# A change to a kernel

A Trainium2 kernel in Tile. Each change is traced through the code before it is run; then its result is given, and at the end why.

## The inputs

The reference program's inputs, by name, type and shape:

~~~text
L0_attn_x: float32 [16, 256, 128]
L0_attn_W_qkv: float32 [128, 384]
L0_attn_ln_gamma: float32 [8]
L0_attn_ln_beta: float32 [8]
L0_attn_W_proj: float32 [128, 128]
L0_attn_b_proj: float32 [128]
L0_ffn_Wqkv: float32 [6, 128, 3072]
L0_ffn_q_scale: float32 [6, 64]
L0_ffn_k_scale: float32 [6, 64]
L0_ffn_Wo: float32 [6, 1024, 128]
L0_ffn_ln_g: float32 [6, 128]
L0_ffn_ln_b: float32 [6, 128]
L0_ffn_W1: float32 [6, 128, 682]
L0_ffn_b1: float32 [6, 682]
L0_ffn_W2: float32 [6, 341, 128]
L0_ffn_b2: float32 [6, 128]
~~~

## The kernel

This version passes the check below. Parts that the changes do not touch are left out, as marked.

~~~python
from contextlib import ExitStack
import numpy as np
import concourse.bass as bass
import concourse.tile as tile
from concourse import mybir
from concourse.masks import make_identity
from concourse._compat import with_exitstack
F32 = mybir.dt.float32
FR = mybir.dt.float32r
HP = mybir.dt.float16
BF = mybir.dt.bfloat16
AF = mybir.ActivationFunctionType
ALU = mybir.AluOpType
AX = mybir.AxisListType
PSUM = bass.MemoryType.PSUM
DEPTH = 6
LAYERS = 6
WB = 2
NV = 3
NK, NQ = 2, 3
LAG_S, LAG_A, LAG_W = 1, 2, 4
OFF_S, OFF_A, OFF_W, OFF_F = -0.5, 0.3, 0.5, 0.0
LOAD_AT = 9
LASTG = 1
TAIL = True
LASTA, LASTS = 1, 1
SPLIT = (3, 1, 1, 2, 1)
SPLIT0 = (2, 2, 2, 1, 1)
USE = dict(p=0, s=1, a=2, v=3, t=3, w=1, f=4)
LQ0, LH0, LS0, LO0, LN0 = 2, 4, 6, 7, 9
F0 = (0.3, 0.3, 0.6, 0.4, 0.6, 0.3)
NB = 16
NG = 4
GB = 4
H = 16
EPS = 1e-5
CHUNKS = ((0, 128), (128, 128), (256, 85))
QPRE = 2.0
KPRE = 4.0
MAXK = 16.0
MASK = 32768.0
PK = 192
VPRE = 16.0
WOPRE = 64.0
@with_exitstack
def kernel_body(
# ... lines 47 to 63 left out
    b2,
    tabs,
    selk,
    selq,
    edges,
    gk,
    out,
):
    nc = tc.nc
    V, S, G, T = nc.vector, nc.scalar, nc.gpsimd, nc.tensor
    dma = nc.sync.dma_start
    const = ctx.enter_context(tc.tile_pool(name="const", bufs=1))
    dpool = ctx.enter_context(tc.tile_pool(name="dram", bufs=1, space=bass.MemoryType.DRAM))
    ident = const.tile([128, 128], F32, name="ident")
    make_identity(nc, ident)
    onesm = const.tile([128, 128], F32, name="onesm")
    G.memset(onesm, 1.0 / 128.0)
    center = const.tile([128, 128], F32, name="center")
    V.tensor_tensor(center, ident, onesm, ALU.subtract)
    epst = const.tile([128, 1], F32, name="epst")
    G.memset(epst, EPS)
    tiny = const.tile([128, 1], F32, name="tiny")
    G.memset(tiny, 1e-36)
    gkt = const.tile([128, 1], F32, name="gkt")
    dma(gkt, gk)
    xg = [const.tile([128, GB, 257], F32, name=f"xg{g}") for g in range(NG)]
    for g in range(NG):
        G.memset(xg[g][64:128, :, 0:1], 0.0)
    r1d = [dpool.tile([128, 8, 128], F32, name=f"r1d{g}") for g in range(NG)]
    edge = const.tile([128, 144], HP, name="edge")
    dma(edge, edges)
    wpool = ctx.enter_context(tc.tile_pool(name="wpool", bufs=1))
    w2t = wpool.tile([128, 3, 128], F32, name="w2t")
    G.memset(w2t, 0.0)
    b1t = wpool.tile([128, 2, 3], F32, name="b1t")
    G.memset(b1t, 0.0)
    w1hl = wpool.tile([128, 2, 2, 384], FR, name="w1hl")
    wohl = wpool.tile([128, 2, 8, 128], HP, name="wohl")
    b2t = wpool.tile([128, 1], F32, name="b2t")
    wq = [wpool.tile([128, 2, 512], FR, name=f"wqkv{n}") for n in range(6)]
    tqs = {}
    def load_qkv(i, n):
        raw = wpool.tile([128, 512], F32, name="wraw", bufs=2)
        dma(raw, wqkv[i][:, n * 512 : n * 512 + 512])
        V.tensor_copy(wq[n][:, 0], raw)
        G.tensor_tensor(wq[n][:, 1], raw, wq[n][:, 0].bitcast(F32), ALU.subtract)
    def load_tq(i):
        tq = wpool.tile([128, 2, 2, 2, 2, 32], F32, name="tq", bufs=2)
        raw = wpool.tile([128, 512], F32, name="wraw", bufs=2)
        tab = raw.rearrange("p (s j f g d) -> p s j f g d", s=2, j=2, f=2, g=2)
        dma(tab, tabs)
        raw = wpool.tile([128, 512], F32, name="wraw", bufs=2)
        for s, src in ((0, qsc), (1, ksc)):
            rep = raw[:, s * 64 : s * 64 + 64]
            dma(rep, src[i].partition_broadcast(128))
            for pt in range(2):
                V.tensor_tensor(
                    tq[:, s, pt],
                    tab[:, s, pt],
                    rep.rearrange("p (f o d) -> p f o d", f=2, o=1).to_broadcast([128, 2, 2, 32]),
                    ALU.mult,
                )
        tqs[i] = tq
    def load_wo(i):
        for hb in range(2):
            rawf = wpool.tile([128, 4, 128], F32, name="wraw", bufs=2)
            dma(rawf, wo[i][:, hb * 4 : hb * 4 + 4])
            S.activation(wohl[:, 0, hb * 4 : hb * 4 + 4], rawf, AF.Copy, scale=WOPRE)
            V.scalar_tensor_tensor(
                wohl[:, 1, hb * 4 : hb * 4 + 4], rawf, WOPRE, wohl[:, 0, hb * 4 : hb * 4 + 4], ALU.mult, ALU.subtract
            )
    def column(dst, src):
        dma(dst, src.rearrange("(f o) -> f o", o=1))
    def load_w1(i, bank):
        gb = wpool.tile([128, 2], F32, name="gb", bufs=1)
        column(gb[:, 0:1], lng[i])
        column(gb[:, 1:2], lnb[i])
        for t in range(2):
            raw = wpool.tile([128, 512], F32, name="wraw", bufs=2)
# ... lines 143 to 158 left out
    def load_w2(i):
        for n, (a, k) in enumerate(CHUNKS):
            dma(w2t[0:k, n], w2[i][a : a + k])
        column(b2t, b2[i])
    S.preload_act_table_set("natural_log_exp_and_others")
    def merge(parts):
        todo = []
        for off, n, gen in parts:
            for c in range(n):
                todo.append(((c + off) / n, len(todo), gen))
        for _, _, gen in sorted(todo, key=lambda e: e[:2]):
            next(gen, None)
    def first_attention(p1, p2, p3, pqp, psp0, pop, pyp, ptp=None):
        ptp = ptp or pyp
        def rsqrt(dst, src, scale):
# ... lines 174 to 178 left out
            a = p3.tile([128, n], F32, name=f"rqa{n}")
            b = p3.tile([128, n], F32, name=f"rqb{n}")
# ... lines 181 to 187 left out
        def row_stats(xt, pre):
            mu = p3.tile([128, 4], F32, name=f"{pre}mu")
            rs = p3.tile([128, 4], F32, name=f"{pre}rs")
            sq = p3.tile([128, 128], F32, name="sq0")
            for t in range(4):
                S.activation(sq, xt[:, t], AF.Copy, scale=-1.0 / 128.0, accum_out=mu[:, t : t + 1])
            for t in range(4):
                S.activation(sq, xt[:, t], AF.Square, bias=mu[:, t : t + 1], accum_out=rs[:, t : t + 1])
            rsqrt(rs, rs, 1.0 / 128.0)
            return mu, rs
        U = {}
        class Unit:
            pass
        def load_x(u):
            e = U[u] = Unit()
            e.xt = p3.tile([128, 4, 128], F32, name="xt", bufs=5)
            dma(e.xt, x_in[2 * u : 2 * u + 2].rearrange("b (j t) c -> t (b j) c", j=2))
        w0r = p1.tile([128, 384], F32, name="w0r", bufs=1)
        load_x(0)
        dma(w0r, w0)
        wp = p3.tile([128, 2, 128], F32, name="wp", bufs=1)
        for c in range(2):
            dma(wp[c * 64 : c * 64 + 64], wp0)
        gam = p1.tile([128, 8], F32, name="gam", bufs=1)
        bet = p1.tile([128, 8], F32, name="bet", bufs=1)
        bpt = p3.tile([128, 128], F32, name="bpt", bufs=1)
# ... lines 214 to 216 left out
        pm = pqp.tile([128, 512], F32, name="pq")
# ... lines 218 to 220 left out
        wm = p1.tile([128, 32], F32, name="wm", bufs=1)
# ... lines 222 to 224 left out
        w0hl = p1.tile([128, 2, 384], FR, name="w0hl", bufs=1)
# ... lines 226 to 228 left out
        v0 = [p3.tile([128, 2, 8, 18], HP, name=f"v0_{t}", bufs=1) for t in range(NV0)]
# ... lines 230 to 232 left out
        def stage_load(u):
# ... lines 234 to 237 left out
            e.rv = p1.tile([128, 4], F32, name="rv")
            V.tensor_scalar(e.rv, e.rs, VPRE, None, ALU.mult)
            yield
            e.xnt = p1.tile([128, 2, 4, 128], FR, name="xnt")
            pt = ptp.tile([128, 4, 128], F32, name="pt" if ptp is not pyp else "py")
# ... lines 243 to 248 left out
        def stage_qkv(u):
            e = U[u]
            e.qk = p1.tile([128, 4, 256], F32, name="qk")
            for t in range(4):
                pq = pqp.tile([128, 512], F32, name="pq")
# ... lines 254 to 263 left out
            sq = p1.tile([128, 128, 8], F32, name="sqk")
            S.activation(sq, qk3, AF.Square)
            sm = p1.tile([128, 128], F32, name="sm")
# ... lines 267 to 272 left out
        def stage_heads(u):
            e = U[u]
            e.hl = []
            for s in range(2):
                src = e.qk[:, :, s * 128 : s * 128 + 128].rearrange("p t (h d) -> p t h d", d=8)
                hl = p1.tile([128, 4, 16, 4, 8], HP, name=f"hl{s}")
# ... lines 279 to 286 left out
                tr = p2.tile([128, 4, 4, 128], HP, name=f"tr{s}")
# ... lines 288 to 292 left out
        def stage_soft(u, n2):
            e = U[u]
            p0 = p2.tile([128, 2, 8, 128], F32, name="p0")
            for n in range(2):
                t = 2 * n2 + n
                for jj in range(2):
                    ps = psp0.tile([128, 4, 2, 64], F32, name="ps")
# ... lines 300 to 311 left out
                    nm = p2.tile([128, 8], F32, name="nm0", bufs=4)
# ... lines 313 to 322 left out
            for n in range(2):
                pf = p0[:, n]
                S.activation(pf, pf, AF.Exp)
                ph = p2.tile([128, 2, 8, 128], HP, name="ph")
                S.copy(ph[:, 0], pf)
                G.tensor_tensor(ph[:, 1], pf, ph[:, 0], ALU.subtract)
                e.pt[n] = p3.tile([128, 16, 128], HP, name="pt0", bufs=3)
                nc.sync.dma_start_transpose(e.pt[n], ph.rearrange("p l m k -> p (l m k)"))
                yield
        def stage_out(u, n2):
            e = U[u]
            for n in range(2):
# ... lines 335 to 337 left out
                o0 = p3.tile([128, 2, 8, 8], F32, name="o0")
                for c in range(2):
                    r = slice(64 * c, 64 * c + 64)
                    po = pop.tile([128, 8, 18], F32, name="po")
# ... lines 342 to 345 left out
                    rc = p3.tile([128, 8], F32, name="rc0")
# ... lines 347 to 356 left out
                py = pyp.tile([128, 512], F32, name="py")
                T.transpose(py[:, 0:128], o0.rearrange("p c a b -> p (c a b)"), ident)
                ot0 = p3.tile([128, 128], F32, name="ot0")
                S.copy(ot0, py[:, 0:128])
                py = pyp.tile([128, 512], F32, name="py")
# ... lines 362 to 373 left out
        def stage_norm(u):
# ... lines 375 to 378 left out
            xn = p3.tile([128, 4, 128], F32, name="xn")
# ... lines 380 to 383 left out
            pt = ptp.tile([128, 4, 128], F32, name="pt" if ptp is not pyp else "py")
# ... lines 385 to 390 left out
        NU = 8
        for k in range(2 * NU + LN0):
# ... lines 393 to 407 left out
            if LAYERS and k == LOAD_AT + 7:
                load_tq(0)
                load_wo(0)
                load_w1(0, lambda: pqp.tile([128, 512], F32, name="pq"))
                load_w2(0)
    def layernorm_half(sq, dst, src, bank):
        pm = bank()
        n = src.shape[1]
        T.matmul(pm.rearrange("p (b t) -> p b t", b=n), center, src, start=True, stop=True)
        S.activation(sq, pm, AF.Square)
        pm = bank()
        T.matmul(pm, onesm, sq, start=True, stop=True)
        S.activation(sq, pm, AF.Ln, bias=epst)
        S.activation(sq, sq, AF.Exp, scale=-0.5)
        V.tensor_tensor(
            dst.rearrange("p (b t) -> p b t", b=n), src, sq.rearrange("p (b t) -> p b t", b=n), ALU.mult
        )
    with ExitStack() as st:
        fas = [st.enter_context(tc.tile_pool(name=f"fa{n}", bufs=2)) for n in range(3)]
        fps = [
            st.enter_context(tc.tile_pool(name=f"fp{n}", bufs=k, space=PSUM)) for n, k in enumerate(SPLIT0)
        ]
        first_attention(*fas, *fps)
    banks = [ctx.enter_context(tc.tile_pool(name=f"bank{n}", bufs=k, space=PSUM)) for n, k in enumerate(SPLIT)]
    def bank(kind):
        n = USE[kind]
        return banks[n].tile([128, 512], F32, name=f"bank{n}")
    front = ctx.enter_context(tc.tile_pool(name="front", bufs=WB))
    keep = ctx.enter_context(tc.tile_pool(name="keep", bufs=1))
    hold = ctx.enter_context(tc.tile_pool(name="hold", bufs=1))
    work = ctx.enter_context(tc.tile_pool(name="work", bufs=WB))
    kas = [keep.tile([128, H * 160 + 32], HP, name=f"kas{n}") for n in range(NV)]
    for n in range(NV):
        G.memset(kas[n][:, 0 : H * 160].rearrange("p (h k) -> p h k", k=160)[:, :, 128:160], 0.0)
        G.memset(kas[n][:, H * 160 :], 0.0)
    vbs = [keep.tile([128, H, 65], F32, name=f"vb{n}") for n in range(NV)]
    for n in range(NV):
        G.memset(vbs[n][:, :, 64:65], 1.0 / VPRE)
    kms = [keep.tile([128, H * PK + 32], HP, name=f"kms{n}") for n in range(NK)]
    qms = [hold.tile([128, H, 128], HP, name=f"qms{n}") for n in range(NQ)]
    for n in range(NK):
        G.memset(kms[n][:, H * PK :], 0.0)
    def fill(n):
        if n < NK:
            dma(
                kms[n][64:128, 0 : H * PK].rearrange("p (h k) -> p h k", k=PK),
                selk.unsqueeze(1).to_broadcast([64, H, PK]),
            )
        if n < NQ:
            dma(qms[n][64:128], selq.unsqueeze(1).to_broadcast([64, H, 128]))
    tiles = {}
    total = LAYERS * 32
    class Tl:
        pass
    def stage_x(t):
        i, r = divmod(t, 32)
        g, r = divmod(r, 8)
        b, j = divmod(r, 2)
        d = tiles[t] = Tl()
        d.t, d.i, d.g, d.b, d.j = t, i, g, b, j
        if j == 0:
            xhl = front.tile([128, 2, 2, 4, 32], FR, name="xhl", bufs=2)
            xb = xg[g][:, b, 0:256].rearrange("p (j w t) -> p j w t", j=2, w=4)[:, :, ::-1]
            S.copy(xhl[:, 0], xb)
            V.tensor_tensor(xhl[:, 1], xb, xhl[:, 0].bitcast(F32), ALU.subtract)
            d.xhl = xhl.rearrange("p a j s t -> p a j (s t)")
        else:
            d.xhl = tiles[t - 1].xhl
    def project(d, n):
        pp = bank("p")
        for q, (a, c) in enumerate(((0, 0), (0, 1), (1, 0))):
            T.matmul(pp, d.xhl[:, a, d.j], wq[n][:, c], start=(q == 0), stop=(q == 2))
        if d.t % 32 == 31 and d.i + 1 < LAYERS:
            load_qkv(d.i + 1, n)
        return pp
    def stage_p(t):
        d = tiles[t]
        tq = tqs[d.i]
        d.qt = front.tile([128, H, 128], HP, name="qt", bufs=3)
        d.km, d.qm = kms[t % NK], qms[t % NQ]
        d.ka = kas[t % NV]
        d.kat = d.ka[:, 0 : H * 160].rearrange("p (h k) -> p h k", k=160)
        for s in (1, 0):
            r = front.tile([128, 16], F32, name="r", bufs=3)
            mcs = []
            for hb in range(2):
                pp = project(d, 2 * s + hb)
                p4 = pp.rearrange("p (h f d) -> p h f d", f=2, d=32)
                prod = front.tile([128, 8, 2, 2, 32], F32, name="mc", bufs=2)
                V.tensor_tensor(
                    prod,
                    p4.unsqueeze(3).to_broadcast([128, 8, 2, 2, 32]),
                    tq[:, s, d.j].unsqueeze(1).to_broadcast([128, 8, 2, 2, 32]),
                    ALU.mult,
                )
                mc = front.tile([128, 8, 64], F32, name="sum", bufs=5)
                m2 = prod.rearrange("p h f g d -> p h f (g d)")
                sq = front.tile([128, 8, 64], F32, name="sq")
                S.activation(sq, pp.rearrange("p (h d) -> p h d", d=64), AF.Square)
                V.tensor_reduce(r[:, hb * 8 : hb * 8 + 8], sq, AX.X, ALU.add)
                (V if t % 2 and s and hb == 0 else G).tensor_tensor(mc, m2[:, :, 0], m2[:, :, 1], ALU.add)
                mcs.append(mc)
                if hb == 0:
                    yield
            S.activation(r, r, AF.Ln, bias=tiny)
            S.activation(r, r, AF.Exp, scale=-0.5)
            G.tensor_scalar(r, r, 1e12, None, ALU.min)
            for hb in range(2):
                mc = mcs[hb]
                rb = r[:, hb * 8 : hb * 8 + 8]
                G.tensor_tensor(mc, mc, rb.unsqueeze(2).to_broadcast([128, 8, 64]), ALU.mult)
                hl = front.tile([128, 8, 2, 64], HP, name="hl", bufs=4)
                hi, lo = hl[:, :, 1 - s], hl[:, :, s]
                S.copy(hi, mc)
                G.tensor_tensor(lo, mc, hi, ALU.subtract)
                hs = slice(hb * 8, hb * 8 + 8)
                dst = d.kat[:, hs, 0:128] if s else d.qt[:, hs]
                nc.sync.dma_start_transpose(dst, hl.rearrange("p h a d -> p (h a d)"))
            yield
        d.vb = vbs[t % NV]
        for hb in range(2):
            pp = project(d, 4 + hb)
            S.copy(d.vb[:, hb * 8 : hb * 8 + 8, 0:64], pp.rearrange("p (h d) -> p h d", d=64))
            if hb:
                if d.j:
                    p = tiles[t - 1]
                    V.tensor_scalar(d.kat[:, :, 128:160], p.kat[:, :, 0:32], gkt, None, ALU.mult)
            yield
    def spans(d, u):
        if u == 0:
            return 0, 96
        return 64, (96 if d.j else 64)
    def stage_s(t):
        d = tiles[t]
        nm = work.tile([128, 2, 8], F32, name="nm", bufs=3)
        dma(d.qm[0:64], d.qt[64:128])
        km = d.km[0:64, 0 : H * PK].rearrange("p (h k) -> p h k", k=PK)
        for u in range(2):
            dma(km[:, :, 96 * u : 96 * u + 96], d.kat[0:64, :, 64 * u : 64 * u + 96])
        kb = d.km[0:127, 0 : H * PK].rearrange("p (h w k) -> p h w k", w=6, k=32)
        for u in range(2):
            ps = bank("p" if t >= total - LASTS else "s").rearrange("p (m q) -> p m q", q=64)
            for m in range(8):
                for a in range(2):
                    for w in range(2):
                        h, r0, c0 = 2 * m + a, 64 * a + 32 * w, 64 * u + 32 * w
                        keys = kb[:, h, 3 * u + w : 3 * u + w + 2]
                        if c0 == 96 and d.j == 0:
                            keys = keys[:, 0:1].to_broadcast([127, 2, 32])
                        T.matmul(
                            ps[r0 : r0 + 32, m].rearrange("p (w k) -> p w k", w=2),
                            d.qm[0:127, h, c0 : c0 + 32],
                            keys,
                            start=True,
                            stop=True,
                        )
            V.tensor_reduce(nm[:, u], ps, AX.X, ALU.max, negate=True)
            yield
        d.va = work.tile([128, H, 65], F32, name="va", bufs=2)
        dma(d.va[0:64], d.vb[64:128])
        if d.j:
            dma(d.va[64:96], tiles[t - 1].vb[0:32])
        pm = bank("t")[0:16, 0:128]
        T.transpose(pm, nm.rearrange("p c m -> p (c m)"), ident)
        mr = work.tile([16, 2, 64], HP, name="mr", bufs=2)
        S.activation(mr, pm.rearrange("p (a q) -> p a q", a=2), AF.Copy, scale=1.0 / MAXK)
        for u in range(2):
            dma(
                d.qm[127:128].rearrange("p (m a) q -> p m a q", a=2)[:, :, :, 64 * u : 64 * u + 64],
                mr[8 * u : 8 * u + 8],
            )
        yield
    def stage_a(t):
        d = tiles[t]
        ohl = work.tile([128, 2, 2, 8, 64], HP, name="ohl", bufs=2)
        pts, ofs = {}, {}
        def scores(u, a):
            k0, rows = spans(d, u)
            if a == 0:
                pts[u] = work.tile([96, 2, 8, 64], F32, name="pt", bufs=2)
            pa = bank("p" if t >= total - LASTA else "a").rearrange("p (m q) -> p m q", q=64)
            for f in range(2):
                for m in range(8):
                    h = 2 * m + a
                    c0 = (h * PK + 96 * u, h * 160 + k0)[f]
                    w = (d.km, d.ka)[f][:, c0 : c0 + 128]
                    q = (d.qm, d.qt)[f][:, h, u * 64 : u * 64 + 64]
                    T.matmul(pa[:, m], w, q, start=(f == 0 and m == 0), stop=False)
            T.matmul(
                pa[:, :, 0:64:63],
                edge[:, 0:128],
                edge[:, 128:144].rearrange("p (m q) -> p m q", q=2),
                start=False,
                stop=True,
            )
            S.activation(pts[u][:rows, a], pa[:rows], AF.Exp)
        def values(u, mb):
            _, rows = spans(d, u)
            vv = d.va if u else d.vb
            po = bank("v")[:, 0:260].rearrange("p (m d) -> p m d", d=65)
            for m in range(4):
                for a in range(2):
                    mm = mb * 4 + m
                    T.matmul(
                        po[64 * a : 64 * a + 64, m],
                        pts[u][:rows, a, mm],
                        vv[:rows, mm * 2 + a],
                        start=True,
                        stop=True,
                    )
            rc = work.tile([128, 4], F32, name="rc", bufs=4)
            V.reciprocal(rc, po[:, :, 64])
            if mb == 0:
                ofs[u] = work.tile([128, 8, 64], F32, name="of", bufs=2)
            of = ofs[u][:, mb * 4 : mb * 4 + 4]
            V.tensor_tensor(of, po[:, :, 0:64], rc.unsqueeze(2).to_broadcast([128, 4, 64]), ALU.mult)
            if mb == 1:
                S.copy(ohl[:, 0, u], ofs[u])
                V.tensor_tensor(ohl[:, 1, u], ofs[u], ohl[:, 0, u], ALU.subtract)
        for f, *p in (
            (scores, 0, 0),
            (scores, 0, 1),
            (scores, 1, 0),
            (values, 0, 0),
            (scores, 1, 1),
            (values, 0, 1),
            (values, 1, 0),
            (values, 1, 1),
        ):
            f(*p)
            if (f, *p) == (values, 1, 1):
                d.ot = work.tile([128, 2, 2, 4, 128], HP, name="ot", bufs=2)
                nc.sync.dma_start_transpose(
                    d.ot.rearrange("p l c m q -> p (l c m) q"), ohl.rearrange("p l c m d -> p (l c m d)")
                )
            yield
    def stage_w(t):
        d = tiles[t]
        py = bank("w")
        n = 0
        for pq in range(4):
            for hp in range(2):
                for l, e in ((0, 0), (0, 1), (1, 0)):
                    T.matmul(
                        py[:, 0:128].rearrange("p (c q) -> p c q", c=2),
                        wohl[:, e, pq * 2 + hp],
                        d.ot[:, l, :, pq, hp * 64 : hp * 64 + 64],
                        start=(n == 0),
                        stop=(n == 23),
                    )
                    n += 1
        yv = py[:, 0:128].rearrange("p (s t) -> p s t", t=32)
        for a in range(2):
            r = slice(64 * a, 64 * a + 64)
            c0 = 128 * d.j + a
            xv = xg[d.g][r, d.b, c0 : c0 + 128].rearrange("p (w t) -> p w t", t=32)[:, ::-1]
            V.scalar_tensor_tensor(xv, yv[r], 1.0 / (VPRE * WOPRE), xv, ALU.mult, ALU.add)
        if t % 32 == 31 and d.i + 1 < LAYERS:
            load_wo(d.i + 1)
        yield
    def emit_out(b, nb):
        g, k = divmod(b, GB)
        n = 2 * nb
        pool, name, bufs = (front, "sum", 5) if b >= NB - 2 else (work, "of", 2)
        r1 = pool.tile([128, 4, 128], F32, name=name, bufs=bufs)[:, 0:n]
        dma(r1, r1d[g][:, 2 * k : 2 * k + n])
        pool, name, bufs = (front, "sum", 5) if b >= NB - 2 else (work, "gt", 1)
        yt = pool.tile([128, 12 if name == "gt" else 4, 128], F32, name=name, bufs=bufs)[:, 0:n]
        for a in range(2):
            r = slice(64 * a, 64 * a + 64)
            pm = bank("p")[:, 0:256].rearrange("p (t c) -> p t c", c=64)[:, 0:n]
            for t in range(n):
                c0 = t % 2 * 128 + a
                T.transpose(pm[:, t], xg[g][r, k + t // 2, c0 : c0 + 128], ident[r, r])
            V.tensor_tensor(yt[:, :, r], pm, r1[:, :, r], ALU.add)
        dma(out[b : b + nb].rearrange("b (j t) c -> t (b j) c", j=2), yt)
    def stage_f(i, b, nb):
        last = i == LAYERS - 1
        final = b + nb == NB
        w = 256 * nb
        turn = []
        def psum():
            kind = "f"
            if last and b == NB - 1:
                turn.append(0)
                kind = "asf"[len(turn) % 3]
            elif last and b >= NB - 2 * LASTG:
                kind = "p"
            return bank(kind)[:, 0:w]
        g, k = divmod(b, GB)
        if last and b == NB - 1:
            xhl = front.tile([128, 2, 512], FR, name="mc", bufs=2)[:, :, 0:w]
            xf = front.tile([128, 512], F32, name="sum", bufs=5)[:, 0:w]
        else:
            xhl = work.tile([128, 2, 512], FR, name="xnhl", bufs=1)[:, :, 0:w]
            xf = None
        gt = work.tile([128, 3, 512], F32, name="gt", bufs=1)[:, :, 0:w]
        if xf is None:
# ... lines 706 to 710 left out
        def proj(t, n):
            pm = psum()
            for q, (a, c) in enumerate(((0, 0), (0, 1), (1, 0))):
                T.matmul(pm, w1hl[:, c, t, n * 128 : n * 128 + 128], xhl[:, a], start=(q == 0), stop=(q == 2))
            return pm
# ... lines 716 to 733 left out
        pm = psum()
# ... lines 735 to 747 left out
    for t in range(total + LAG_W + 8 if LAYERS else 0):
        if t == 0:
            stage_x(0)
        fill(t)
        if t + 1 < total:
            if (t + 1) % 32 == 0:
                load_tq((t + 1) // 32)
            stage_x(t + 1)
        parts = []
        if t < total:
            parts.append((0.0, 6, stage_p(t)))
        if 0 <= t - LAG_S < total:
            parts.append((OFF_S, 3, stage_s(t - LAG_S)))
        if 0 <= t - LAG_A < total:
            parts.append((OFF_A, 8, stage_a(t - LAG_A)))
        if 0 <= t - LAG_W < total:
            parts.append((OFF_W, 1, stage_w(t - LAG_W)))
        f = t - LAG_W - 4
        if TAIL and f == total - 6:
            parts.append((OFF_F, 8, stage_f(LAYERS - 1, NB - 2, 1)))
        if TAIL and f == total - 4:
            ffn = stage_f(LAYERS - 1, NB - 1, 1)
# ... lines 770 to 777 left out
def _constants():
    f = np.float32
    half = np.arange(0, 64, 2, dtype=f)
    inv_freq = (f(1.0) / np.power(f(10000.0), (half / f(64)).astype(f))).astype(f)
    t = np.arange(256, dtype=f)
    ang = (t[:, None] * inv_freq[None, :]).astype(f)
    cos = np.cos(ang.astype(np.float64))
    sin = np.sin(ang.astype(np.float64))
    base = ((half + f(0.4 * 64)) / f(1.4 * 64)).astype(f).astype(np.float64)
    power = ((t - 128) / 16).astype(np.float64)
    scale = base[None, :] ** power[:, None]
    e = np.rint(4 * np.log2(base))
    tabs = np.zeros((128, 2, 2, 2, 2, 32), f)
    order = np.concatenate([np.arange(32 * w, 32 * w + 32) for w in (3, 2, 1, 0)])
    for pt in range(2):
        rows = pt * 128 + order
        fr = 2.0 ** (e if pt == 0 else -e)
        for s in range(2):
            m = scale[rows] * fr * QPRE if s == 0 else KPRE / (scale[rows] * fr)
            tabs[:, s, pt, 0, 0] = tabs[:, s, pt, 1, 1] = cos[rows] * m
            tabs[:, s, pt, 0, 1] = sin[rows] * m
            tabs[:, s, pt, 1, 0] = -sin[rows] * m
    gk = np.tile((2.0 ** (2 * e)).astype(f), 4)[:, None]
    r = np.arange(32)[:, None]
    kk = np.arange(32)[None, :]
    gt, lt = kk > r, kk < r
    al, no = np.ones((32, 32), bool), np.zeros((32, 32), bool)
    even = np.concatenate([gt, lt, al, gt, lt, al], 1)
    odd = np.concatenate([al, gt, lt, al, gt, lt], 1)
    both = even[0:1] & odd[31:32]
    rows = np.concatenate([even[1:31], odd[1:31], both, even[31:32], odd[0:1]])
    selk = np.zeros((64, PK), np.float16)
    selk[:63] = np.where(rows, -MASK, 0.0)
    selk[63] = MAXK
    selq = np.zeros((64, 128), np.float16)
    for w in range(4):
        for q in range(32):
            if w % 2:
                row = 62 if q == 0 else 60 if q == 31 else 29 + q
            else:
                row = 60 if q == 0 else 61 if q == 31 else q - 1
            selq[row, 32 * w + q] = MASK
    edges = np.zeros((128, 144), np.float16)
    edges[0, 95] = edges[1, 0] = -MASK
    edges[0, 128::2] = edges[1, 129::2] = MASK
    return {"tabs": tabs, "selk": selk, "selq": selq, "edges": edges, "gk": gk}
_INS = [
# ... lines 825 to 841 left out
_OUTS = [((16, 256, 128), "float32")]
def kernel(**inputs):
# ... lines 844 to 847 left out
    def add(name, a):
        a = np.ascontiguousarray(a)
        arrays[name] = a
        args.append(nc.dram_tensor(name, a.shape, mybir.dt.from_np(a.dtype), kind="ExternalInput").ap())
    for name in _INS:
        a = np.asarray(inputs[name])
        if name == "L0_attn_W_proj":
            a = a.reshape(8, 2, 8, 128).transpose(0, 2, 1, 3).reshape(64, 2, 128)
        if name == "L0_ffn_Wo":
            a = a.reshape(DEPTH, 4, 2, 2, 64, 128).transpose(0, 2, 4, 1, 3, 5).reshape(DEPTH, 128, 8, 128)
        add(f"in_{name}_dram", a)
    for name, a in _constants().items():
        add(f"const_{name}_dram", a)
    for i, (shape, dtype) in enumerate(_OUTS):
        dt = mybir.dt.from_np(np.dtype(dtype))
        args.append(nc.dram_tensor(f"out_{i}_dram", shape, dt, kind="ExternalOutput").ap())
# ... lines 864 to 869 left out
~~~

## The check

Each version is built for the chip and then run in the instruction-level simulator with its race detector on. The run must end, and the outputs must be finite and agree with the reference within bounds. A version can fail by a data race, a semaphore race, a deadlock, NaN or inf, wrong values, a read of memory that it has not written, or a refusal by the build. The simulator fills memory that was never written with NaN and refuses most reads of bytes that still belong to an earlier tile. Tile gives a tile its slot at its first write; tiles of one tag take their slots in the order in which the code first writes them, while other ready work may be reordered; a deadlock over slots is found when the kernel is built.

## Change 1, to the kernel above

~~~diff
--- before.py
+++ after.py
@@ -17,16 +17,15 @@
 LAYERS = 6
 WB = 2
 NV = 3
-NK, NQ = 2, 3
-LAG_S, LAG_A, LAG_W = 1, 2, 4
-OFF_S, OFF_A, OFF_W, OFF_F = -0.5, 0.3, 0.5, 0.0
+NSUM = 8
+LAG_T, LAG_S, LAG_V, LAG_W = 1, 1, 2, 4
+OFF_T, OFF_S, OFF_V, OFF_W, OFF_F = -2.5, 1.0, 0.3, 0.5, 0.0
 LOAD_AT = 9
 LASTG = 1
 TAIL = True
-LASTA, LASTS = 1, 1
-SPLIT = (3, 1, 1, 2, 1)
+SPLIT = (2, 1, 2, 2, 1)
 SPLIT0 = (2, 2, 2, 1, 1)
-USE = dict(p=0, s=1, a=2, v=3, t=3, w=1, f=4)
+USE = dict(p=0, t=1, s=2, v=3, w=4, f=4)
 LQ0, LH0, LS0, LO0, LN0 = 2, 4, 6, 7, 9
 F0 = (0.3, 0.3, 0.6, 0.4, 0.6, 0.3)
 NB = 16
@@ -37,9 +36,7 @@
 CHUNKS = ((0, 128), (128, 128), (256, 85))
 QPRE = 2.0
 KPRE = 4.0
-MAXK = 16.0
-MASK = 32768.0
-PK = 192
+MASK = 1e30
 VPRE = 16.0
 WOPRE = 64.0
 @with_exitstack
@@ -63,10 +60,7 @@
     w2,
     b2,
     tabs,
-    selk,
-    selq,
-    edges,
-    gk,
+    masks,
     out,
 ):
     nc = tc.nc
@@ -84,14 +78,10 @@
     G.memset(epst, EPS)
     tiny = const.tile([128, 1], F32, name="tiny")
     G.memset(tiny, 1e-36)
-    gkt = const.tile([128, 1], F32, name="gkt")
-    dma(gkt, gk)
     xg = [const.tile([128, GB, 257], F32, name=f"xg{g}") for g in range(NG)]
     for g in range(NG):
         G.memset(xg[g][64:128, :, 0:1], 0.0)
     r1d = [dpool.tile([128, 8, 128], F32, name=f"r1d{g}") for g in range(NG)]
-    edge = const.tile([128, 144], HP, name="edge")
-    dma(edge, edges)
     wpool = ctx.enter_context(tc.tile_pool(name="wpool", bufs=1))
     w2t = wpool.tile([128, 3, 128], F32, name="w2t")
     G.memset(w2t, 0.0)
@@ -434,27 +424,20 @@
         return banks[n].tile([128, 512], F32, name=f"bank{n}")
     front = ctx.enter_context(tc.tile_pool(name="front", bufs=WB))
     keep = ctx.enter_context(tc.tile_pool(name="keep", bufs=1))
-    hold = ctx.enter_context(tc.tile_pool(name="hold", bufs=1))
     work = ctx.enter_context(tc.tile_pool(name="work", bufs=WB))
-    kas = [keep.tile([128, H * 160 + 32], HP, name=f"kas{n}") for n in range(NV)]
+    identr = keep.tile([128, 128], FR, name="identr")
+    V.tensor_copy(identr, ident)
+    identb = keep.tile([128, 128], BF, name="identb")
+    V.tensor_copy(identb, ident)
+    maskf = keep.tile([128, 2, 64], F32, name="maskf")
+    dma(maskf, masks)
+    maskb = keep.tile([128, 2, 64], BF, name="maskb")
+    V.tensor_copy(maskb, maskf)
+    vbs = [keep.tile([128, 2, 8, 65], F32, name=f"vb{n}") for n in range(NV)]
     for n in range(NV):
-        G.memset(kas[n][:, 0 : H * 160].rearrange("p (h k) -> p h k", k=160)[:, :, 128:160], 0.0)
-        G.memset(kas[n][:, H * 160 :], 0.0)
-    vbs = [keep.tile([128, H, 65], F32, name=f"vb{n}") for n in range(NV)]
-    for n in range(NV):
-        G.memset(vbs[n][:, :, 64:65], 1.0 / VPRE)
-    kms = [keep.tile([128, H * PK + 32], HP, name=f"kms{n}") for n in range(NK)]
-    qms = [hold.tile([128, H, 128], HP, name=f"qms{n}") for n in range(NQ)]
-    for n in range(NK):
-        G.memset(kms[n][:, H * PK :], 0.0)
-    def fill(n):
-        if n < NK:
-            dma(
-                kms[n][64:128, 0 : H * PK].rearrange("p (h k) -> p h k", k=PK),
-                selk.unsqueeze(1).to_broadcast([64, H, PK]),
-            )
-        if n < NQ:
-            dma(qms[n][64:128], selq.unsqueeze(1).to_broadcast([64, H, 128]))
+        G.memset(vbs[n][:, :, :, 64:65], 1.0 / VPRE)
+    vw0 = [keep.tile([128, 8, 65], F32, name=f"vw0_{j}") for j in range(2)]
+    G.memset(vw0[0], 0.0)
     tiles = {}
     total = LAYERS * 32
     class Tl:
@@ -469,7 +452,7 @@
             xhl = front.tile([128, 2, 2, 4, 32], FR, name="xhl", bufs=2)
             xb = xg[g][:, b, 0:256].rearrange("p (j w t) -> p j w t", j=2, w=4)[:, :, ::-1]
             S.copy(xhl[:, 0], xb)
-            V.tensor_tensor(xhl[:, 1], xb, xhl[:, 0].bitcast(F32), ALU.subtract)
+            G.tensor_tensor(xhl[:, 1], xb, xhl[:, 0].bitcast(F32), ALU.subtract)
             d.xhl = xhl.rearrange("p a j s t -> p a j (s t)")
         else:
             d.xhl = tiles[t - 1].xhl
@@ -483,10 +466,7 @@
     def stage_p(t):
         d = tiles[t]
         tq = tqs[d.i]
-        d.qt = front.tile([128, H, 128], HP, name="qt", bufs=3)
-        d.km, d.qm = kms[t % NK], qms[t % NQ]
-        d.ka = kas[t % NV]
-        d.kat = d.ka[:, 0 : H * 160].rearrange("p (h k) -> p h k", k=160)
+        d.nat = {}
         for s in (1, 0):
             r = front.tile([128, 16], F32, name="r", bufs=3)
             mcs = []
@@ -500,12 +480,12 @@
                     tq[:, s, d.j].unsqueeze(1).to_broadcast([128, 8, 2, 2, 32]),
                     ALU.mult,
                 )
-                mc = front.tile([128, 8, 64], F32, name="sum", bufs=5)
+                mc = front.tile([128, 8, 64], F32, name="sum", bufs=NSUM)
                 m2 = prod.rearrange("p h f g d -> p h f (g d)")
                 sq = front.tile([128, 8, 64], F32, name="sq")
                 S.activation(sq, pp.rearrange("p (h d) -> p h d", d=64), AF.Square)
                 V.tensor_reduce(r[:, hb * 8 : hb * 8 + 8], sq, AX.X, ALU.add)
-                (V if t % 2 and s and hb == 0 else G).tensor_tensor(mc, m2[:, :, 0], m2[:, :, 1], ALU.add)
+                G.tensor_tensor(mc, m2[:, :, 0], m2[:, :, 1], ALU.add)
                 mcs.append(mc)
                 if hb == 0:
                     yield
@@ -516,146 +496,150 @@
                 mc = mcs[hb]
                 rb = r[:, hb * 8 : hb * 8 + 8]
                 G.tensor_tensor(mc, mc, rb.unsqueeze(2).to_broadcast([128, 8, 64]), ALU.mult)
-                hl = front.tile([128, 8, 2, 64], HP, name="hl", bufs=4)
-                hi, lo = hl[:, :, 1 - s], hl[:, :, s]
-                S.copy(hi, mc)
-                G.tensor_tensor(lo, mc, hi, ALU.subtract)
-                hs = slice(hb * 8, hb * 8 + 8)
-                dst = d.kat[:, hs, 0:128] if s else d.qt[:, hs]
-                nc.sync.dma_start_transpose(dst, hl.rearrange("p h a d -> p (h a d)"))
+            d.nat[s] = mcs
             yield
-        d.vb = vbs[t % NV]
+        d.vb = vb = vbs[t % NV]
         for hb in range(2):
             pp = project(d, 4 + hb)
-            S.copy(d.vb[:, hb * 8 : hb * 8 + 8, 0:64], pp.rearrange("p (h d) -> p h d", d=64))
-            if hb:
-                if d.j:
-                    p = tiles[t - 1]
-                    V.tensor_scalar(d.kat[:, :, 128:160], p.kat[:, :, 0:32], gkt, None, ALU.mult)
-            yield
-    def spans(d, u):
-        if u == 0:
-            return 0, 96
-        return 64, (96 if d.j else 64)
+            S.copy(
+                vb[:, :, hb * 4 : hb * 4 + 4, 0:64],
+                pp.rearrange("p (m a d) -> p a m d", a=2, d=64),
+            )
+            if hb == 0:
+                yield
+        d.v31 = work.tile([128, 8, 65], F32, name="v31", bufs=2)
+        d.vw2 = work.tile([128, 8, 65], F32, name="vw2", bufs=2)
+        d.vw0 = vw0[d.j]
+        dma(d.v31[64:128], vb[0:64, 1])
+        dma(d.v31[0:64], vb[64:128, 0])
+        for a in range(2):
+            dma(d.vw2[64 * a : 64 * a + 64], vb[32:96, a])
+            dma(d.vw0[64 * a : 64 * a + 32], vb[96:128, a])
+            if d.j:
+                dma(d.vw0[64 * a + 32 : 64 * a + 64], tiles[t - 1].vb[0:32, a])
+        yield
+    def stage_t(t):
+        d = tiles[t]
+        d.kt = front.tile([128, 8, 128], F32, name="kt", bufs=4)
+        d.qt = front.tile([128, 8, 128], F32, name="qt", bufs=2)
+        for s, dst in ((1, d.kt), (0, d.qt)):
+            for hb in range(2):
+                pt = bank("t").rearrange("p (m q) -> p m q", q=128)
+                src = d.nat[s][hb].rearrange("p (m a) d -> p m (a d)", a=2)
+                for m in range(4):
+                    T.transpose(pt[:, m], src[:, m], ident)
+                S.copy(dst[:, hb * 4 : hb * 4 + 4], pt)
+                yield
     def stage_s(t):
         d = tiles[t]
-        nm = work.tile([128, 2, 8], F32, name="nm", bufs=3)
-        dma(d.qm[0:64], d.qt[64:128])
-        km = d.km[0:64, 0 : H * PK].rearrange("p (h k) -> p h k", k=PK)
-        for u in range(2):
-            dma(km[:, :, 96 * u : 96 * u + 96], d.kat[0:64, :, 64 * u : 64 * u + 96])
-        kb = d.km[0:127, 0 : H * PK].rearrange("p (h w k) -> p h w k", w=6, k=32)
-        for u in range(2):
-            ps = bank("p" if t >= total - LASTS else "s").rearrange("p (m q) -> p m q", q=64)
-            for m in range(8):
+        pss = []
+        for a in range(2):
+            ps = bank("s").rearrange("p (m k) -> p m k", k=64)
+            T.matmul(
+                ps,
+                identb,
+                maskb[:, d.j].unsqueeze(1).to_broadcast([128, 8, 64]),
+                start=True,
+                stop=False,
+                skip_group_check=True,
+            )
+            pss.append(ps)
+        for m in range(8):
+            for s in range(4):
                 for a in range(2):
-                    for w in range(2):
-                        h, r0, c0 = 2 * m + a, 64 * a + 32 * w, 64 * u + 32 * w
-                        keys = kb[:, h, 3 * u + w : 3 * u + w + 2]
-                        if c0 == 96 and d.j == 0:
-                            keys = keys[:, 0:1].to_broadcast([127, 2, 32])
+                    r = slice(64 * a, 64 * a + 64)
+                    q = slice(32 * s, 32 * s + 32)
+                    n = 2 if s < 3 else 1
+                    T.matmul(
+                        pss[a][q, m, 0 : 32 * n],
+                        d.qt[r, m, q],
+                        d.kt[r, m, 32 * s : 32 * s + 32 * n],
+                        start=False,
+                        stop=False,
+                        skip_group_check=True,
+                    )
+                if s == 3 and d.j:
+                    for a in range(2):
+                        r = slice(64 * a, 64 * a + 64)
                         T.matmul(
-                            ps[r0 : r0 + 32, m].rearrange("p (w k) -> p w k", w=2),
-                            d.qm[0:127, h, c0 : c0 + 32],
-                            keys,
-                            start=True,
-                            stop=True,
+                            pss[a][q, m, 32:64],
+                            d.qt[r, m, q],
+                            tiles[t - 1].kt[r, m, 0:32],
+                            start=False,
+                            stop=False,
+                            skip_group_check=True,
                         )
-            V.tensor_reduce(nm[:, u], ps, AX.X, ALU.max, negate=True)
-            yield
-        d.va = work.tile([128, H, 65], F32, name="va", bufs=2)
-        dma(d.va[0:64], d.vb[64:128])
-        if d.j:
-            dma(d.va[64:96], tiles[t - 1].vb[0:32])
-        pm = bank("t")[0:16, 0:128]
-        T.transpose(pm, nm.rearrange("p c m -> p (c m)"), ident)
-        mr = work.tile([16, 2, 64], HP, name="mr", bufs=2)
-        S.activation(mr, pm.rearrange("p (a q) -> p a q", a=2), AF.Copy, scale=1.0 / MAXK)
-        for u in range(2):
-            dma(
-                d.qm[127:128].rearrange("p (m a) q -> p m a q", a=2)[:, :, :, 64 * u : 64 * u + 64],
-                mr[8 * u : 8 * u + 8],
-            )
+        nms = []
+        for a in range(2):
+            nm = work.tile([128, 8], FR, name="nm", bufs=4)
+            V.tensor_reduce(nm, pss[a], AX.X, ALU.max, negate=True)
+            nms.append(nm)
         yield
-    def stage_a(t):
-        d = tiles[t]
-        ohl = work.tile([128, 2, 2, 8, 64], HP, name="ohl", bufs=2)
-        pts, ofs = {}, {}
-        def scores(u, a):
-            k0, rows = spans(d, u)
-            if a == 0:
-                pts[u] = work.tile([96, 2, 8, 64], F32, name="pt", bufs=2)
-            pa = bank("p" if t >= total - LASTA else "a").rearrange("p (m q) -> p m q", q=64)
-            for f in range(2):
-                for m in range(8):
-                    h = 2 * m + a
-                    c0 = (h * PK + 96 * u, h * 160 + k0)[f]
-                    w = (d.km, d.ka)[f][:, c0 : c0 + 128]
-                    q = (d.qm, d.qt)[f][:, h, u * 64 : u * 64 + 64]
-                    T.matmul(pa[:, m], w, q, start=(f == 0 and m == 0), stop=False)
+        d.p = work.tile([128, 8, 2, 64], F32, name="p", bufs=2)
+        for a in range(2):
             T.matmul(
-                pa[:, :, 0:64:63],
-                edge[:, 0:128],
-                edge[:, 128:144].rearrange("p (m q) -> p m q", q=2),
+                pss[a],
+                identr,
+                nms[a].unsqueeze(2).to_broadcast([128, 8, 64]),
                 start=False,
                 stop=True,
+                skip_group_check=True,
             )
-            S.activation(pts[u][:rows, a], pa[:rows], AF.Exp)
-        def values(u, mb):
-            _, rows = spans(d, u)
-            vv = d.va if u else d.vb
-            po = bank("v")[:, 0:260].rearrange("p (m d) -> p m d", d=65)
+            S.activation(d.p[:, :, a], pss[a], AF.Exp)
+        yield
+        d.pt = work.tile([128, 8, 128], F32, name="pt", bufs=2)
+        for mb in range(2):
+            pb = bank("t").rearrange("p (m q) -> p m q", q=128)
             for m in range(4):
-                for a in range(2):
-                    mm = mb * 4 + m
-                    T.matmul(
-                        po[64 * a : 64 * a + 64, m],
-                        pts[u][:rows, a, mm],
-                        vv[:rows, mm * 2 + a],
-                        start=True,
-                        stop=True,
-                    )
-            rc = work.tile([128, 4], F32, name="rc", bufs=4)
-            V.reciprocal(rc, po[:, :, 64])
-            if mb == 0:
-                ofs[u] = work.tile([128, 8, 64], F32, name="of", bufs=2)
-            of = ofs[u][:, mb * 4 : mb * 4 + 4]
-            V.tensor_tensor(of, po[:, :, 0:64], rc.unsqueeze(2).to_broadcast([128, 4, 64]), ALU.mult)
-            if mb == 1:
-                S.copy(ohl[:, 0, u], ofs[u])
-                V.tensor_tensor(ohl[:, 1, u], ofs[u], ohl[:, 0, u], ALU.subtract)
-        for f, *p in (
-            (scores, 0, 0),
-            (scores, 0, 1),
-            (scores, 1, 0),
-            (values, 0, 0),
-            (scores, 1, 1),
-            (values, 0, 1),
-            (values, 1, 0),
-            (values, 1, 1),
-        ):
-            f(*p)
-            if (f, *p) == (values, 1, 1):
-                d.ot = work.tile([128, 2, 2, 4, 128], HP, name="ot", bufs=2)
+                T.transpose(pb[:, m], d.p[:, mb * 4 + m].rearrange("p a k -> p (a k)"), ident)
+            S.copy(d.pt[:, mb * 4 : mb * 4 + 4], pb)
+            yield
+    def stage_v(t):
+        d = tiles[t]
+        ohl = work.tile([128, 2, 8, 2, 64], HP, name="ohl", bufs=2)
+        vv = {
+            (0, 0): d.vb[:, 0],
+            (2, 1): d.vb[:, 1],
+            (0, 1): d.v31,
+            (2, 0): d.v31,
+            (1, 0): d.vw2,
+            (1, 1): d.vw2,
+            (3, 0): d.vw0,
+            (3, 1): d.vw0,
+        }
+        for mb in range(2):
+            po = [bank("v")[:, 0:260].rearrange("p (m d) -> p m d", d=65) for a in range(2)]
+            for m in range(4):
+                for s in range(4):
+                    for a in range(2):
+                        r = slice(64 * a, 64 * a + 64)
+                        q = slice(32 * s, 32 * s + 32)
+                        mm = mb * 4 + m
+                        T.matmul(po[a][q, m], d.pt[r, mm, q], vv[s, a][r, mm], start=True, stop=True)
+            of = work.tile([128, 4, 2, 64], F32, name="of", bufs=2)
+            for a in range(2):
+                rc = work.tile([128, 4], F32, name="rc", bufs=4)
+                V.reciprocal(rc, po[a][:, :, 64])
+                V.tensor_tensor(
+                    of[:, :, a], po[a][:, :, 0:64], rc.unsqueeze(2).to_broadcast([128, 4, 64]), ALU.mult
+                )
+            h = slice(mb * 4, mb * 4 + 4)
+            S.copy(ohl[:, 0, h], of)
+            G.tensor_tensor(ohl[:, 1, h], of, ohl[:, 0, h], ALU.subtract)
+            if mb:
+                d.ot = work.tile([128, 2, 8, 128], HP, name="ot", bufs=2)
                 nc.sync.dma_start_transpose(
-                    d.ot.rearrange("p l c m q -> p (l c m) q"), ohl.rearrange("p l c m d -> p (l c m d)")
+                    d.ot.rearrange("p l m q -> p (l m) q"), ohl.rearrange("p l m a d -> p (l m a d)")
                 )
             yield
     def stage_w(t):
         d = tiles[t]
         py = bank("w")
         n = 0
-        for pq in range(4):
-            for hp in range(2):
-                for l, e in ((0, 0), (0, 1), (1, 0)):
-                    T.matmul(
-                        py[:, 0:128].rearrange("p (c q) -> p c q", c=2),
-                        wohl[:, e, pq * 2 + hp],
-                        d.ot[:, l, :, pq, hp * 64 : hp * 64 + 64],
-                        start=(n == 0),
-                        stop=(n == 23),
-                    )
-                    n += 1
+        for m in range(8):
+            for l, e in ((0, 0), (0, 1), (1, 0)):
+                T.matmul(py[:, 0:128], wohl[:, e, m], d.ot[:, l, m], start=(n == 0), stop=(n == 23))
+                n += 1
         yv = py[:, 0:128].rearrange("p (s t) -> p s t", t=32)
         for a in range(2):
             r = slice(64 * a, 64 * a + 64)
@@ -668,10 +652,10 @@
     def emit_out(b, nb):
         g, k = divmod(b, GB)
         n = 2 * nb
-        pool, name, bufs = (front, "sum", 5) if b >= NB - 2 else (work, "of", 2)
+        pool, name, bufs = (front, "sum", NSUM) if b >= NB - 2 else (work, "of", 2)
         r1 = pool.tile([128, 4, 128], F32, name=name, bufs=bufs)[:, 0:n]
         dma(r1, r1d[g][:, 2 * k : 2 * k + n])
-        pool, name, bufs = (front, "sum", 5) if b >= NB - 2 else (work, "gt", 1)
+        pool, name, bufs = (front, "sum", NSUM) if b >= NB - 2 else (work, "gt", 1)
         yt = pool.tile([128, 12 if name == "gt" else 4, 128], F32, name=name, bufs=bufs)[:, 0:n]
         for a in range(2):
             r = slice(64 * a, 64 * a + 64)
@@ -690,14 +674,14 @@
             kind = "f"
             if last and b == NB - 1:
                 turn.append(0)
-                kind = "asf"[len(turn) % 3]
+                kind = "tvf"[len(turn) % 3]
             elif last and b >= NB - 2 * LASTG:
                 kind = "p"
             return bank(kind)[:, 0:w]
         g, k = divmod(b, GB)
         if last and b == NB - 1:
             xhl = front.tile([128, 2, 512], FR, name="mc", bufs=2)[:, :, 0:w]
-            xf = front.tile([128, 512], F32, name="sum", bufs=5)[:, 0:w]
+            xf = front.tile([128, 512], F32, name="sum", bufs=NSUM)[:, 0:w]
         else:
             xhl = work.tile([128, 2, 512], FR, name="xnhl", bufs=1)[:, :, 0:w]
             xf = None
@@ -748,20 +732,20 @@
     for t in range(total + LAG_W + 8 if LAYERS else 0):
         if t == 0:
             stage_x(0)
-        fill(t)
         if t + 1 < total:
             if (t + 1) % 32 == 0:
                 load_tq((t + 1) // 32)
             stage_x(t + 1)
         parts = []
-        if t < total:
-            parts.append((0.0, 6, stage_p(t)))
-        if 0 <= t - LAG_S < total:
-            parts.append((OFF_S, 3, stage_s(t - LAG_S)))
-        if 0 <= t - LAG_A < total:
-            parts.append((OFF_A, 8, stage_a(t - LAG_A)))
-        if 0 <= t - LAG_W < total:
-            parts.append((OFF_W, 1, stage_w(t - LAG_W)))
+        for lag, off, n, stage in (
+            (0, 0.0, 6, stage_p),
+            (LAG_T, OFF_T, 4, stage_t),
+            (LAG_S, OFF_S, 4, stage_s),
+            (LAG_V, OFF_V, 2, stage_v),
+            (LAG_W, OFF_W, 1, stage_w),
+        ):
+            if 0 <= t - lag < total:
+                parts.append((off, n, stage(t - lag)))
         f = t - LAG_W - 4
         if TAIL and f == total - 6:
             parts.append((OFF_F, 8, stage_f(LAYERS - 1, NB - 2, 1)))
@@ -786,41 +770,21 @@
     base = ((half + f(0.4 * 64)) / f(1.4 * 64)).astype(f).astype(np.float64)
     power = ((t - 128) / 16).astype(np.float64)
     scale = base[None, :] ** power[:, None]
-    e = np.rint(4 * np.log2(base))
     tabs = np.zeros((128, 2, 2, 2, 2, 32), f)
     order = np.concatenate([np.arange(32 * w, 32 * w + 32) for w in (3, 2, 1, 0)])
     for pt in range(2):
         rows = pt * 128 + order
-        fr = 2.0 ** (e if pt == 0 else -e)
         for s in range(2):
-            m = scale[rows] * fr * QPRE if s == 0 else KPRE / (scale[rows] * fr)
+            m = scale[rows] * QPRE if s == 0 else KPRE / scale[rows]
             tabs[:, s, pt, 0, 0] = tabs[:, s, pt, 1, 1] = cos[rows] * m
             tabs[:, s, pt, 0, 1] = sin[rows] * m
             tabs[:, s, pt, 1, 0] = -sin[rows] * m
-    gk = np.tile((2.0 ** (2 * e)).astype(f), 4)[:, None]
-    r = np.arange(32)[:, None]
-    kk = np.arange(32)[None, :]
-    gt, lt = kk > r, kk < r
-    al, no = np.ones((32, 32), bool), np.zeros((32, 32), bool)
-    even = np.concatenate([gt, lt, al, gt, lt, al], 1)
-    odd = np.concatenate([al, gt, lt, al, gt, lt], 1)
-    both = even[0:1] & odd[31:32]
-    rows = np.concatenate([even[1:31], odd[1:31], both, even[31:32], odd[0:1]])
-    selk = np.zeros((64, PK), np.float16)
-    selk[:63] = np.where(rows, -MASK, 0.0)
-    selk[63] = MAXK
-    selq = np.zeros((64, 128), np.float16)
-    for w in range(4):
-        for q in range(32):
-            if w % 2:
-                row = 62 if q == 0 else 60 if q == 31 else 29 + q
-            else:
-                row = 60 if q == 0 else 61 if q == 31 else q - 1
-            selq[row, 32 * w + q] = MASK
-    edges = np.zeros((128, 144), np.float16)
-    edges[0, 95] = edges[1, 0] = -MASK
-    edges[0, 128::2] = edges[1, 129::2] = MASK
-    return {"tabs": tabs, "selk": selk, "selq": selq, "edges": edges, "gk": gk}
+    i = np.arange(32)[:, None]
+    k = np.arange(32)[None, :]
+    both = np.concatenate([k > i, k < i], 1)
+    first = np.concatenate([k > i, k < 32 + 0 * i], 1)
+    masks = np.stack([np.concatenate([both] * 3 + [last]) for last in (first, both)], 1)
+    return {"tabs": tabs, "masks": np.where(masks, -MASK, 0.0).astype(f)}
 _INS = [
     "L0_attn_x",
     "L0_attn_W_qkv",
@@ -854,7 +818,7 @@
         if name == "L0_attn_W_proj":
             a = a.reshape(8, 2, 8, 128).transpose(0, 2, 1, 3).reshape(64, 2, 128)
         if name == "L0_ffn_Wo":
-            a = a.reshape(DEPTH, 4, 2, 2, 64, 128).transpose(0, 2, 4, 1, 3, 5).reshape(DEPTH, 128, 8, 128)
+            a = a.reshape(DEPTH, 8, 128, 128).transpose(0, 2, 1, 3)
         add(f"in_{name}_dram", a)
     for name, a in _constants().items():
         add(f"const_{name}_dram", a)
~~~

### Trace

1. Hunks in order.
- Constants: NSUM=8, new lags and offsets, SPLIT=(2,1,2,2,1), USE remapped, MASK=1e30, MAXK and PK gone.
- Arguments: `masks` replaces `selk, selq, edges, gk`; tiles `gkt`, `edge` gone.
- Setup: `identr`, `identb`, `maskf`, `maskb`, `vbs` as [128,2,8,65], `vw0`; `kas`, `kms`, `qms`, `fill` gone.
- stage_x: one subtract moves from V to G.
- stage_p: normalised tiles stay in tag `sum`; V copies go to `v31`, `vw2`, `vw0`.
- stage_t: new, PE transposes into `kt` (bufs 4) and `qt` (bufs 2).
- stage_s: mask matmul, scores, max, shift, Exp, transposed P.
- stage_v and stage_w: new V operands, `ohl`/`ot` layout, 24 matmuls.
- emit_out and stage_f: NSUM and bank kinds "tvf". Loop: five parts. Host: `tabs`, `masks`, Wo reshape.

2. Arguments. The body ends `tabs, masks, out`; `_constants` returns tabs, then masks. Each mask block is 32x64, four make 128x64, and the stack on axis 1 gives (128,2,64), which is `maskf`'s shape. Types are float32. This matches.

3. PSUM and SBUF space. SPLIT sums to 8 banks, each tile 2 KiB. SBUF bytes removed per partition: gkt and edge 292, kas 15552, kms 12416, qms 12288, qt 12288, sum 10240, hl 8192, va 8320, pt 8192, nm and mr 704; about 88.5 KB. Added: identities and masks 1536, vw0 4160, sum 16384, v31 and vw2 8320, kt 16384, qt 8192, p 8192, pt 8192, nm 128; about 71.5 KB. The version is smaller.

4. Yields against counts. stage_p yields 4 times in q/k, once after V hb 0, once at the end: 6. stage_t yields 2*2=4. stage_s yields after the max, after Exp, and twice in the mb loop: 4. stage_v 2, stage_w 1. No tail is left unexecuted.

5. Order within an iteration. Keys (c+off)/n: stage_t -0.625, -0.375, -0.125, 0.125; stage_p 0, .167 up to .833; stage_s .25, .5, .75, 1.0; stage_v .15, .65; stage_w .5. Could stage_s(t-1) read `kt` or `qt` before they are traced? The last stage_t step is 0.125 and the first stage_s step .25, so the writes come first. `tiles[t - 1].kt` was traced one iteration earlier.

6. Slots. `sum`: tile t takes four while t-1's four are read by stage_t; t-2's are done, and 4+4=8 fits. `kt`: tiles t and t-1 live, 4 slots. `pt`: tile t first written in iteration t+1, read in t+2 at .15 and .65; pt(t+2) is written in iteration t+3. `v31` and `vw2`: tile t+2 is allocated at .833 of iteration t+2, after stage_v(t) at .65. `ot`: stage_w(t) reads at .5 of iteration t+4, ot(t+2) is written at .65. No cycle appears.

7. Fixed buffers. `vw0[d.j]` has one copy per parity. Does stage_p(t+2) overwrite it before stage_v(t) reads it? The DMAs sit in the .833 step, the reads at .15 and .65 of the same iteration, so the reads are earlier in program order and Tile records a write-after-read wait. `vbs` has three copies; tile t+3 writes after iteration t+2.

8. Who writes the V bytes. `vb` columns 0:64 come from two S.copy calls covering m 0:4 and 4:8, column 64 from the memset. `v31` is filled 64:128 and 0:64. `vw2` gets 64 rows for each a. `vw0[1]` gets rows 64a..64a+32 and 64a+32..64a+64. `vw0[0]` misses the second group, but `G.memset(vw0[0], 0.0)` wrote it. No unwritten bytes are read.

9. V mapping. P transposed has partition 64a+k, where k covers slots s and s+1. (0,0) reads vb 0:64 head a=0; (2,1) reads vb 64:128 head a=1; (0,1) reads v31 upper, from vb[0:64,1]; (2,0) reads v31 lower, from vb[64:128,0]; (1,a) reads rows 32:96; (3,a) reads rows 96:128 plus the previous tile's slot 0. All agree.

10. Mask meaning. Slots are windows 3,2,1,0, so slot s+1 is the previous window. Own keys are masked where k>i, previous keys where k<i, equal to the old gt and lt. For j=0 slot 3 the second half is fully masked; n=1 leaves it at -1e30 from the mask matmul, which covers all 512 columns. Is anything infinite? 0 times 1e30 is 0, the bf16 value is finite, and Exp gives 0. The diagonal key is always allowed, so the denominator is positive.

11. PSUM accumulation. The mask matmul alone has start=True and sets the bits of the whole bank; all score matmuls and the shift use start=False and so add. The vector reduction reads mid-group; the Trainium skill's PSUM page says that the hardware allows a synchronised read of a partial sum, every matmul into `pss[a]` here has `skip_group_check=True`, and Tile orders the PE write, read and later write by bank.

12. Row tiles. Scores for a=0 use rows 0:64, for a=1 rows 64:128. Do two row tiles write one bank together? `pss[a]` and `po[a]` are separate tiles, so each bank sees one 64-row tile. The PSUM page's measured collision is between different row tiles of one tiling mode. The 128-row mask and shift matmuls do share `pss[1]` with the tile at row 64, but they occupy all 128 rows, so they are not of one tiling mode with the 64-row score matmuls. Outputs start at 0, 32, 64 or 96, legal column tiles. A small doubt stays about the simulator's view.

13. Shift precision. `nm` is FR, so the maximum is rounded, but one shift per query and head cancels against column 64 of V. The output dtype FR on `tensor_reduce` is new in the printed code; the operation is a maximum, not an addition, so precision of accumulation is not at stake. The Trainium skill does not say how a builder judges it.

14. Engine legality. G.tensor_tensor in stage_x, stage_p and stage_v touches only SBUF. Transposes are F32 in and out. The DMA transpose source is 2*8*2*64=2048 fp16 columns into 16 blocks of 128, issued from sync.

15. Projection. `ot` block (l,m) has partition 64a+d. Wo as (D,8,128,128) transposed gives row 128m+64a+d at [row, m], and head 2m+a matches V's `(m a d)`. Twenty-four matmuls run n=0..23 with start and stop at the ends. `yv` keeps slot order.

16. Tabs. The frequency factor is dropped from q and k alike. The scale reaches about 0.286^-8, near 22000, and is held in F32; products cancel to the same score.

17. Tail. stage_f for the last batch starts at t=total+4; stage_s ended at total and stage_v at total+1, so banks t and v are free. w and f share one bank; stage_w holds its tile within one step. Part of stage_f is left out.

18. Forecast. No fault follows from the printed lines. The riskiest new access is the 64-row score write at row 64 into the bank opened by the full-row mask matmul, closed by the two not being of one tiling mode, while separate `pss[a]` tiles keep the two 64-row tiles apart. Next is the FR output of the max reduction. A pass is expected.

Verdict before the run: it passes the check (chance of passing: 77 in 100).

### Result

The version passed the check. It also gave the right result on a Trainium2 chip.

## Why change 1 passed

A near version read memory that it had not written, or went out of bounds:

~~~text
RuntimeError: Attempt to read data for sbuf tensor qt_5116 (id: 511) accessed memory that's potentially conflicting with
  - tr0_3847 (line 277, id: 394)
~~~

From that version to this one:

~~~diff
--- before.py
+++ after.py
@@ -20,5 +20,5 @@
 NSUM = 8
 LAG_T, LAG_S, LAG_V, LAG_W = 1, 1, 2, 4
-OFF_T, OFF_S, OFF_V, OFF_W, OFF_F = -1.5, 1.0, 0.3, 0.5, 0.0
+OFF_T, OFF_S, OFF_V, OFF_W, OFF_F = -2.5, 1.0, 0.3, 0.5, 0.0
 LOAD_AT = 9
 LASTG = 1
~~~

`stage_s` reads all of `d.qt` in its first step, for `m in range(8)`, while `stage_t` fills it last. Its four steps write kt first half, kt second half, qt first half, qt second half. `merge` sorts by `(c + off) / n`, and this traced order decides which writes a read depends on.

With `OFF_T` -2.5 the `stage_t` keys are -0.625, -0.375, -0.125 and 0.125. With `OFF_S` 1.0 the first `stage_s` key is 0.25, so both halves of `qt` are written before any score matmul is traced.

The near version differs only in `OFF_T` -1.5. Its keys are -0.375, -0.125, 0.125 and 0.375, so `S.copy(dst[:, hb * 4 : hb * 4 + 4], pt)` for qt's second half falls after 0.25. The score matmuls for m 4 to 7 then precede their writer. The message names `qt_5116` over bytes still belonging to `tr0_3847`, a tile of the first attention. It does not name the instruction; the second-half read is the likely one.

The ordering comes from the code; the refusal of bytes of an earlier tile comes from the check's stated rule and the message. The near version on a chip: not run.

The trace in hindsight. The forecast was right. Step 5 decided it: it set the last `stage_t` key, 0.125, against the first `stage_s` key, .25, which is exactly what the near version reverses. Step 18 ranked the 64-row score write as riskiest instead, but step 5 had already closed the real risk. The result settles the doubts of steps 12 and 13: the simulator and build accepted the row-tile writes and the FR output of the max, and the chip run gave the right result. Step 17 rested partly on left-out lines of `stage_f`.

To carry over. When a change splits a producer and its consumer into interleaved generator stages, compute the merge key of the producer's last write and of the consumer's first read, and check that the write comes first.
